# Rework of engine assignment (edge zeroing, window-shift DMAs, output stores) and of the top-2 routing chain in the conv + LoRA-expert FFN kernel

A Trainium2 kernel in raw Bass, reviewed for correctness before it was run.

## The reference

~~~python
import numpy as np
import jax
import jax.numpy as jnp
def _softmax(x, axis=-1):
    return jax.nn.softmax(x, axis=axis)
def _gelu(x):
    return jax.nn.gelu(x, approximate=True)
def _silu(x):
    return jax.nn.silu(x)
def _sigmoid(x):
    return jax.nn.sigmoid(x)
def _layernorm(x, axis=-1, eps=1e-05):
    m = jnp.mean(x, axis=axis, keepdims=True)
    v = jnp.var(x, axis=axis, keepdims=True)
    return (x - m) / jnp.sqrt(v + eps)
def _scatter_add(tgt, idx, src, axis=0):
    return tgt.at[idx].add(src)
def _segment_sum(src, seg, n):
    return jax.ops.segment_sum(src, seg, n)
kernel_name = 'mk_adaln_ffn_d1_seqx_r8_70fc4b'
def setup_inputs(seed: int=0):
    np.random.seed(seed)
    _w = jnp.asarray
    def _rec_inputs():
        import jax
        import jax.numpy as jnp
        _rk = jax.random.key(seed)
        x = -0.000125 + 0.9999 * jax.random.normal(jax.random.fold_in(_rk, 1), (64, 32, 512), jnp.float32)
        _lenS = 32 - jax.random.randint(jax.random.fold_in(_rk, 7), (64,), 0, max(1, 32 // 4) + 1, jnp.int32)
        _lenS2 = 32 - jax.random.randint(jax.random.fold_in(_rk, 8), (64,), 0, max(1, 32 // 4) + 1, jnp.int32)
        cond_128 = 0.0061147 + 1.02565 * jax.random.normal(jax.random.fold_in(_rk, 11), (64, 128), jnp.float32)
        fside_S_0 = -0.022604 + 0.987366 * jax.random.normal(jax.random.fold_in(_rk, 12), (32,), jnp.float32)
        return (x, cond_128, fside_S_0)
    x, cond_128, fside_S_0 = _rec_inputs()
    def _L0_cond_setup():
        import jax, jax.numpy as jnp
        import numpy as np
        from jax import lax
        N, C_IN, L = (32, 32, 512)
        C_OUT, K, GROUPS = (32, 9, 4)
        C_DIM, PAD, STRIDE = (128, 4, 1)
        key = jax.random.key(seed)
        k1, k2, k3, k4, k5 = jax.random.split(key, 5)
        x = jax.random.normal(k1, (N, C_IN, L), dtype=jnp.float32)
        c = jax.random.normal(k2, (N, C_DIM), dtype=jnp.float32)
        weight = jax.random.normal(k3, (C_OUT, C_IN // GROUPS, K), dtype=jnp.float32)
        c_weight = jax.random.normal(k4, (C_OUT, C_DIM), dtype=jnp.float32)
        bias = jax.random.normal(k5, (C_OUT,), dtype=jnp.float32)
        return {'x': x, 'c': c, 'weight': weight, 'c_weight': c_weight, 'bias': bias}
    _L0_cond_all = _L0_cond_setup()
    _L0_cond_in = {k: v for k, v in _L0_cond_all.items() if k in ('weight', 'c_weight')}
    del _L0_cond_all
    def _L0_ffn_setup():
        import jax, jax.numpy as jnp
        import numpy as np
        BATCH, TOK, DIM, OUT = (4, 256, 512, 512)
        E, R, TOP_K = (8, 16, 2)
        SCALING = 16.0 / R
        key = jax.random.key(seed)
        ks = jax.random.split(key, 6)
        return {'x': jax.random.normal(ks[0], (BATCH, TOK, DIM), dtype=jnp.float32), 'W_base': jax.random.normal(ks[1], (OUT, DIM), dtype=jnp.float32) / np.sqrt(DIM), 'b_base': jax.random.normal(ks[2], (OUT,), dtype=jnp.float32) * 0.01, 'W_gate': jax.random.normal(ks[3], (E, DIM), dtype=jnp.float32) * 0.01, 'A': jax.random.normal(ks[4], (E, R, DIM), dtype=jnp.float32) / np.sqrt(DIM), 'B': jax.random.normal(ks[5], (OUT, OUT // OUT * R * 0 + R), dtype=jnp.float32)[None].repeat(E, 0) * 0.0 + jax.random.normal(ks[5], (E, OUT, R), dtype=jnp.float32) * 0.02}
    _L0_ffn_all = _L0_ffn_setup()
    _L0_ffn_in = {k: v for k, v in _L0_ffn_all.items() if k in ('W_base', 'b_base', 'W_gate', 'A', 'B')}
    del _L0_ffn_all
    return {'x': x, 'cond_128': cond_128, 'fside_S_0': fside_S_0, 'L0_cond_weight': _L0_cond_in['weight'], 'L0_cond_c_weight': _L0_cond_in['c_weight'], 'L0_ffn_W_base': _L0_ffn_in['W_base'], 'L0_ffn_b_base': _L0_ffn_in['b_base'], 'L0_ffn_W_gate': _L0_ffn_in['W_gate'], 'L0_ffn_A': _L0_ffn_in['A'], 'L0_ffn_B': _L0_ffn_in['B']}
def reference(x, cond_128, fside_S_0, L0_cond_weight, L0_cond_c_weight, L0_ffn_W_base, L0_ffn_b_base, L0_ffn_W_gate, L0_ffn_A, L0_ffn_B):
    import jax
    import jax.numpy as jnp
    def _L0_cond_ref(x, c, weight, c_weight, bias):
        import jax, jax.numpy as jnp
        import numpy as np
        from jax import lax
        N, C_IN, L = (32, 32, 512)
        C_OUT, K, GROUPS = (32, 9, 4)
        C_DIM, PAD, STRIDE = (128, 4, 1)
        out = lax.conv_general_dilated(x, weight, window_strides=(STRIDE,), padding=[(PAD, PAD)], dimension_numbers=('NCH', 'OIH', 'NCH'), feature_group_count=GROUPS)
        ctx = jnp.einsum('nd,od->no', c, c_weight)
        out = out + ctx[:, :, None] + bias[None, :, None]
        return out
    def _L0_ffn_ref(x, W_base, b_base, W_gate, A, B):
        import jax, jax.numpy as jnp
        import numpy as np
        BATCH, TOK, DIM, OUT = (4, 256, 512, 512)
        E, R, TOP_K = (8, 16, 2)
        SCALING = 16.0 / R
        result = jnp.einsum('bnd,od->bno', x, W_base) + b_base
        logits = jnp.einsum('bnd,ed->bne', x, W_gate)
        probs = jax.nn.softmax(logits.astype(jnp.float32), axis=-1)
        top_p, top_i = jax.lax.top_k(probs, TOP_K)
        top_p = top_p / jnp.sum(top_p, axis=-1, keepdims=True)
        top_p = top_p.astype(x.dtype)
        route_w = jnp.sum(jax.nn.one_hot(top_i, E, dtype=x.dtype) * top_p[..., None], axis=-2)
        h = jnp.einsum('bnd,erd->bner', x, A)
        hw = h * route_w[..., None]
        delta = jnp.einsum('bner,eor->bno', hw, B)
        return result + delta * SCALING
    x = x + _L0_ffn_ref(_L0_cond_ref(x, cond_128, L0_cond_weight, L0_cond_c_weight, fside_S_0), L0_ffn_W_base, L0_ffn_b_base, L0_ffn_W_gate, L0_ffn_A, L0_ffn_B)
    return x
_drawn_inputs = setup_inputs
def setup_inputs(seed=0):
    import zlib
    import numpy as np
    out = dict(_drawn_inputs(seed))
    spreads = {}
    factors = {'L0_ffn_b_base': 64.0}
    for name, (base, spread) in spreads.items():
        noise = np.random.default_rng([zlib.crc32(name.encode()), seed]).standard_normal(out[name].shape)
        drawn = base * np.exp(spread * noise) if base else spread * noise
        out[name] = jnp.asarray(drawn.astype(out[name].dtype))
    for name, factor in factors.items():
        out[name] = (out[name] * factor).astype(out[name].dtype)
    return out
~~~

## The kernel before

This version failed with a data race:

~~~text
RaceCondition: Serialization hazard (Pool instruction with Q7 core 0 writing SBUF partitions 32-47 then Pool instruction with Q7 core 2 writing SBUF partitions 32-47): the earlier instruction is Pool instruction #8 and engine Pool is only synchronized with Pool instructions through #4 when the current instruction issues; two Q7 cores both reading, or both writing, the same 16 SBUF partitions at the same time can corrupt data and hang the Pool engine (seen on trn2 hardware). Make the Pool engine wait for the earlier instruction's completion before it issues the current one.
Earlier instruction:
I-135 :  PL Memset out=[dt.float32@win1_set+66689:[[2080, 32], [130, 16]]] mode=Const constant=0  update:S[pads_zero]++1
Current instruction:
I-136 :  PL Memset out=[dt.float32@ident_set:[[128, 128], [1, 128]]] mode=Const constant=0  update:S[ident_step]++1
~~~

~~~python
from contextlib import ExitStack
import concourse.bass as bass
from concourse import mybir
ALU = mybir.AluOpType
ACT = mybir.ActivationFunctionType
AX = mybir.AxisListType
F32 = mybir.dt.float32
P = 128
def build(nc, x, cond, bias, conv_w, ctx_w, w_base, b_base, w_gate, lora_a, lora_b, out):
    N, CH, L = x.shape
    _, CG, TAPS = conv_w.shape
    G = CH // CG
    COND = cond.shape[1]
    OUT = w_base.shape[0]
    E, R, _ = lora_a.shape
    ER = E * R
    PH = 4
    Q = L // PH
    T = P // CH
    TG = T * G
    TILES = N // T
    BLK = (PH + TAPS - 1) // PH
    ROWS = PH * CG
    QP = Q + 2
    OB = OUT // P
    PADW = PH * BLK + PH
    NOBODY = -1.0
    assert (Q, T, BLK, ROWS, E, ER, COND, OUT) == (P, 4, 3, 32, 8, P, P, 4 * P) and TILES % 2 == 0
    x_rows = x.rearrange("n c l -> (n c) l").rearrange("(k tg c) l -> k c tg l", tg=TG, c=CG)
    out_rows = out.rearrange("n c l -> (n c) l").rearrange("(k tg c) l -> k c tg l", tg=TG, c=CG)
    with ExitStack() as ctx:
        def sb(name, shape):
            return ctx.enter_context(nc.sbuf_tensor(name, shape, F32))
        def sem(name):
            return ctx.enter_context(nc.semaphore(name))
        def pair(name):
            return [sem(f"{name}_even"), sem(f"{name}_odd")]
        x_sb = sb("x_sb", [P, TILES, L])
        x_ph = [sb(f"x_ph{r}", [P, PH, Q]) for r in range(2)]
        win = [sb(f"win{r}", [P, TG * QP]) for r in range(2)]
        conv_sb = [sb(f"conv_sb{r}", [P, T, Q]) for r in range(2)]
        c_T = [sb(f"c_T{r}", [P, PH, P]) for r in range(2)]
        hw = [sb(f"hw{r}", [P, ER]) for r in range(2)]
        hw_T = [sb(f"hw_T{r}", [P, P]) for r in range(2)]
        out_sb = [sb(f"out_sb{r}", [P, OUT]) for r in range(2)]
        neg_max = sb("neg_max", [P, 1])
        expo = sb("expo", [P, E])
        total = sb("total", [P, 1])
        inv_total = sb("inv_total", [P, 1])
        probs = sb("probs", [P, 2 * E])
        ranked = sb("ranked", [P, E])
        top2 = sb("top2", [P, E])
        rest = sb("rest", [P, 2 * E])
        chosen = sb("chosen", [P, E])
        chosen_sum = sb("chosen_sum", [P, 1])
        inv_chosen = sb("inv_chosen", [P, 1])
        ident = sb("ident", [P, P])
        ones = sb("ones", [1, N])
        b_bc = sb("b_bc", [P, OUT])
        w_nat = sb("w_nat", [P, OB, L])
        a_nat = sb("a_nat", [P, L])
        gate_nat = sb("gate_nat", [E, L])
        b_nat = sb("b_nat", [P, OB, E, R])
        cond_nat = sb("cond_nat", [N, COND])
        ctxw_nat = sb("ctxw_nat", [CH, COND])
        bias_rep = sb("bias_rep", [1, G, PH, CG])
        taps_nat = sb("taps_nat", [CH, CG, TAPS])
        taps_pad = sb("taps_pad", [CH, CG, PADW])
        taps_win = sb("taps_win", [CH, BLK, PH, PH, CG])
        taps_T = sb("taps_T", [ROWS, BLK, PH, CH])
        conv_lhs = sb("conv_lhs", [P, G, PH, CG])
        w_T = sb("w_T", [P, PH, OUT])
        ag_T = sb("ag_T", [P, PH, ER + E])
        b_T = sb("b_T", [P, OUT])
        cond_T = sb("cond_T", [COND, N])
        ctxw_rep = sb("ctxw_rep", [COND, G, PH, CG])
        ctx_T = sb("ctx_T", [P, N])
        bank = [ctx.enter_context(nc.psum_tensor(f"bank{i}", [P, 512], F32)) for i in range(8)]
        conv_ps, trans_ps, low_ps, y_ps = bank[0:2], bank[2:4], bank[4:6], bank[6:8]
        H = slice(0, ER)
        LOGITS = slice(ER, ER + E)
        HW_T = slice(2 * P, 3 * P)
        x_loaded, shuffled, windowed, stored = pair("x_loaded"), pair("shuffled"), pair("windowed"), pair("stored")
        w_loaded, a_loaded, gate_loaded, b_loaded = sem("w_loaded"), sem("a_loaded"), sem("gate_loaded"), sem("b_loaded")
        ctx_loaded, taps_loaded, bb_loaded = sem("ctx_loaded"), sem("taps_loaded"), sem("bb_loaded")
        ident_step, pads_zero, preset = sem("ident_step"), sem("pads_zero"), sem("preset")
        taps_step, tap_order = sem("taps_step"), sem("tap_order")
        prep_done, prep_kept = sem("prep_done"), sem("prep_kept")
        by_phase, conv_done, conv_kept = sem("by_phase"), sem("conv_done"), sem("conv_kept")
        trans_done, c_T_ready = sem("trans_done"), sem("c_T_ready")
        low_done, exp_done, route_step, hw_ready = sem("low_done"), sem("exp_done"), sem("route_step"), sem("hw_ready")
        hw_trans_done, hw_T_ready = sem("hw_trans_done"), sem("hw_T_ready")
        y_done, out_ready, biased = sem("y_done"), sem("out_ready"), sem("biased")
        ROUTE_STEPS = 9
        block = ctx.enter_context(nc.Block())
        def tiles_in_pairs(eng, first, end, step):
            with eng.Fori(first // 2, end // 2) as half:
                step(2 * half, 0)
                step(2 * half + 1, 1)
        @block.sync
        def _(sp):
            def load_x(k, r):
                sp.dma_start(x_sb[:, k, :], x_rows[k]).then_inc(x_loaded[r], 16)
            def shuffle(k, r):
                for b in range(PH):
                    rows = win[r][ROWS + b * CG:ROWS + (b + 1) * CG, :].rearrange("c (tg j) -> c tg j", j=QP)
                    sp.dma_start(rows[:, :, 1:1 + Q], x_ph[r][:, b, :]).then_inc(shuffled[r], 16)
            def step(k, r, start=False, more=True):
                sp.wait_ge(by_phase, k + 1)
                if more:
                    load_x(k + 2, r)
                if not start:
                    sp.wait_ge(conv_done, k - 1)
                shuffle(k, r)
            load_x(0, 0)
            load_x(1, 1)
            sp.wait_ge(pads_zero, 1)
            step(0, 0, start=True)
            step(1, 1, start=True)
            tiles_in_pairs(sp, 2, TILES - 2, step)
            step(TILES - 2, 0, more=False)
            step(TILES - 1, 1, more=False)
        @block.gpsimd
        def _(pool):
            for r in range(2):
                edges = win[r][ROWS:2 * ROWS, :].rearrange("p (tg j) -> p tg j", j=QP)
                pool.memset(edges[:, :, 0:1], 0.0)
                last = pool.memset(edges[:, :, QP - 1:QP], 0.0)
            last.then_inc(pads_zero, 1)
            pool.memset(ident[:, :], 0.0).then_inc(ident_step, 1)
            pool.wait_ge(ident_step, 1)
            pool.affine_select(out=ident[:, :], in_=ident[:, :], compare_op=ALU.not_equal, fill=1.0, base=0,
                               pattern=[[-1, P]], channel_multiplier=1).then_inc(ident_step, 1)
            pool.memset(ones[:, :], 1.0).then_inc(preset, 1)
            def step(k, r, half, first=False):
                pool.wait_ge(shuffled[r], 16 * PH * (half + 1))
                pool.dma_start(win[r][0:ROWS, 1:], win[r][ROWS:2 * ROWS, :-1]).then_inc(windowed[r], 16)
                pool.dma_start(win[r][2 * ROWS:3 * ROWS, :-1], win[r][ROWS:2 * ROWS, 1:]).then_inc(windowed[r], 16)
                if first:
                    pool.wait_ge(bb_loaded, 16)
                pool.wait_ge(by_phase, k + 1)
                pool.tensor_tensor(x_sb[:, k, :], x_sb[:, k, :], b_bc[:, :], ALU.add).then_inc(biased, 1)
            step(0, 0, 0, first=True)
            step(1, 1, 0)
            with pool.Fori(1, TILES // 2) as half:
                step(2 * half, 0, half)
                step(2 * half + 1, 1, half)
        @block.tensor
        def _(pe):
            pe.wait_ge(ident_step, 2)
            pe.wait_ge(ctx_loaded, 48)
            pe.transpose(bank[0][:, 0:N], cond_nat[:, :], ident[0:N, 0:N])
            pe.transpose(bank[0][:, N:N + CH], ctxw_nat[:, :], ident[0:CH, 0:CH]).then_inc(prep_done, 1)
            pe.wait_ge(prep_kept, 1)
            pe.wait_ge(preset, 1)
            pe.matmul(bank[0][:, 0:N], ctxw_rep[:, :, :, :], cond_T[:, :], start=True, stop=False)
            pe.matmul(bank[0][:, 0:N], bias_rep[:, :, :, :], ones[:, :], start=False, stop=True).then_inc(prep_done, 1)
            w_ph = w_nat[:, :, :].rearrange("p ob (q ph) -> p ob q ph", ph=PH)
            a_ph = a_nat[:, :].rearrange("p (q ph) -> p q ph", ph=PH)
            gate_ph = gate_nat[:, :].rearrange("p (q ph) -> p q ph", ph=PH)
            pe.wait_ge(a_loaded, 16)
            for ph in range(PH):
                last = pe.transpose(bank[1][:, ph * P:(ph + 1) * P], a_ph[:, :, ph], ident[:, :])
            last.then_inc(prep_done, 1)
            pe.wait_ge(gate_loaded, 16)
            for ph in range(PH):
                last = pe.transpose(bank[2][:, ph * E:(ph + 1) * E], gate_ph[:, :, ph], ident[0:E, 0:E])
            last.then_inc(prep_done, 1)
            pe.wait_ge(w_loaded, 16)
            for ph in range(PH):
                for ob in range(OB):
                    last = pe.transpose(bank[3 + ph][:, ob * P:(ob + 1) * P], w_ph[:, ob, :, ph], ident[:, :])
                last.then_inc(prep_done, 1)
            pe.wait_ge(b_loaded, 16 * OB)
            for ob in range(OB):
                last = pe.transpose(bank[7][:, ob * P:(ob + 1) * P],
                                    b_nat[:, ob, :, :].rearrange("p e r -> p (e r)"), ident[:, :])
            last.then_inc(prep_done, 1)
            def convolve(k, r, half, early=False):
                pe.wait_ge(windowed[r], 32 * (half + 1))
                if not early:
                    pe.wait_ge(conv_kept, k - 1)
                rows = win[r][0:BLK * ROWS, :].rearrange("p (t g j) -> p t g j", g=G, j=QP)
                for g in range(G):
                    last = pe.matmul(conv_ps[r][g * 32:(g + 1) * 32, :], conv_lhs[0:BLK * ROWS, g, :, :],
                                     rows[:, :, g, 1:1 + Q], start=True, stop=True)
                last.then_inc(conv_done, 1)
            def transpose_c(k, r, early=False):
                pe.wait_ge(conv_kept, k + 1)
                if not early:
                    pe.wait_ge(c_T_ready, k - 1)
                for t in range(T):
                    last = pe.transpose(trans_ps[r][:, t * P:(t + 1) * P], conv_sb[r][:, t, :], ident[:, :])
                last.then_inc(trans_done, 1)
            def low_rank(k, r, early=False):
                pe.wait_ge(c_T_ready, k + 1)
                if not early:
                    pe.wait_ge(hw_T_ready, k - 1)
                for ph in range(PH):
                    last = pe.matmul(low_ps[r][:, 0:ER + E], c_T[r][:, ph, :], ag_T[:, ph, :],
                                     start=(ph == 0), stop=(ph == PH - 1))
                last.then_inc(low_done, 1)
            def base(k, r, early=False):
                if not early:
                    pe.wait_ge(out_ready, k - 1)
                for ph in range(PH):
                    pe.matmul(y_ps[r][:, :], c_T[r][:, ph, :], w_T[:, ph, :], start=(ph == 0), stop=False)
            def transpose_hw(k, r):
                pe.wait_ge(hw_ready, k + 1)
                pe.transpose(low_ps[r][:, HW_T], hw[r][:, :], ident[:, :]).then_inc(hw_trans_done, 1)
            def experts(k, r):
                pe.wait_ge(hw_T_ready, k + 1)
                pe.matmul(y_ps[r][:, :], hw_T[r][:, :], b_T[:, :], start=False, stop=True).then_inc(y_done, 1)
            def step(k, r, half, early=False, prev=True, has_next=True, has_conv=True):
                low_rank(k, r, early)
                if prev:
                    experts(k - 1, 1 - r)
                if has_next:
                    transpose_c(k + 1, 1 - r, early and r == 0)
                base(k, r, early)
                if has_conv:
                    convolve(k + 2, r, half + 1)
                transpose_hw(k, r)
            pe.wait_ge(taps_step, 3)
            pe.wait_ge(prep_kept, 9)
            convolve(0, 0, 0, early=True)
            convolve(1, 1, 0, early=True)
            transpose_c(0, 0, early=True)
            step(0, 0, 0, early=True, prev=False)
            step(1, 1, 0, early=True)
            with pe.Fori(1, TILES // 2 - 1) as half:
                step(2 * half, 0, half)
                step(2 * half + 1, 1, half)
            step(TILES - 2, 0, TILES // 2 - 1, has_conv=False)
            step(TILES - 1, 1, TILES // 2 - 1, has_next=False, has_conv=False)
            experts(TILES - 1, 1)
        @block.scalar
        def _(act):
            act.dma_start(taps_nat[:, :, :], conv_w).then_inc(taps_loaded, 16)
            act.dma_start(cond_nat[:, :], cond).then_inc(ctx_loaded, 16)
            act.dma_start(ctxw_nat[:, :], ctx_w).then_inc(ctx_loaded, 16)
            bias_src = bias.rearrange("(a g s o) -> a g s o", a=1, g=G, s=1).to_broadcast([1, G, PH, CG])
            act.dma_start(bias_rep[:, :, :, :], bias_src).then_inc(ctx_loaded, 16)
            act.dma_start(a_nat[:, :], lora_a.rearrange("e r l -> (e r) l")).then_inc(a_loaded, 16)
            act.dma_start(gate_nat[:, :], w_gate).then_inc(gate_loaded, 16)
            act.dma_start(w_nat[:, :, :], w_base.rearrange("(ob p) l -> p ob l", p=P)).then_inc(w_loaded, 16)
            act.dma_start(b_bc[:, :], b_base.rearrange("(a o) -> a o", a=1).to_broadcast([P, OUT])).then_inc(bb_loaded, 16)
            for ob in range(OB):
                act.dma_start(b_nat[:, ob, :, :],
                              lora_b[:, ob * P:(ob + 1) * P, :].rearrange("e p r -> p e r")).then_inc(b_loaded, 16)
            act.wait_ge(prep_done, 1)
            act.copy(cond_T[:, :], bank[0][:, 0:N])
            cw = bank[0][:, N:N + CH].rearrange("d (g s o) -> d g s o", g=G, s=1).to_broadcast([COND, G, PH, CG])
            act.copy(ctxw_rep[:, :, :, :], cw).then_inc(prep_kept, 1)
            act.wait_ge(prep_done, 2)
            act.copy(ctx_T[:, :], bank[0][:, 0:N]).then_inc(prep_kept, 1)
            act.wait_ge(prep_done, 3)
            act.copy(ag_T[:, :, 0:ER], bank[1][:, :].rearrange("q (ph e) -> q ph e", ph=PH)).then_inc(prep_kept, 1)
            act.wait_ge(prep_done, 4)
            act.copy(ag_T[:, :, ER:ER + E], bank[2][:, 0:PH * E].rearrange("q (ph e) -> q ph e", ph=PH)).then_inc(prep_kept, 1)
            for ph in range(PH):
                act.wait_ge(prep_done, 5 + ph)
                act.copy(w_T[:, ph, :], bank[3 + ph][:, :]).then_inc(prep_kept, 1)
            act.wait_ge(prep_done, 5 + PH)
            act.copy(b_T[:, :], bank[7][:, :]).then_inc(prep_kept, 1)
            def exponentials(k, r):
                act.wait_ge(route_step, ROUTE_STEPS * k + 1)
                act.activation(expo[:, :], low_ps[r][:, LOGITS], ACT.Exp, bias=neg_max[:, :],
                               accum_out=total[:, :]).then_inc(exp_done, 1)
            def keep_c_T(k, r):
                act.wait_ge(trans_done, k + 1)
                src = trans_ps[r][:, :].rearrange("q (tg ph o) -> q ph o tg", ph=PH, o=CG)
                act.copy(c_T[r][:, :, :].rearrange("q ph (o tg) -> q ph o tg", o=CG), src).then_inc(c_T_ready, 1)
            def keep_hw_T(k, r, early=False):
                act.wait_ge(hw_trans_done, k + 1)
                if not early:
                    act.wait_ge(y_done, k - 1)
                act.copy(hw_T[r][:, :], low_ps[r][:, HW_T]).then_inc(hw_T_ready, 1)
            def store(k, r):
                act.wait_ge(out_ready, k + 1)
                act.dma_start(out_rows[k], out_sb[r][:, :]).then_inc(stored[r], 16)
            def step(k, r, early=False, prev=True, has_next=True):
                exponentials(k, r)
                if has_next:
                    keep_c_T(k + 1, 1 - r)
                if prev:
                    store(k - 1, 1 - r)
                keep_hw_T(k, r, early)
            keep_c_T(0, 0)
            step(0, 0, early=True, prev=False)
            step(1, 1, early=True)
            tiles_in_pairs(act, 2, TILES - 2, step)
            step(TILES - 2, 0)
            step(TILES - 1, 1, has_next=False)
            store(TILES - 1, 1)
            for r in range(2):
                act.wait_ge(stored[r], 16 * TILES // 2)
        @block.vector
        def _(dve):
            def split_phases(k, r, half, early=False):
                dve.wait_ge(x_loaded[r], 16 * (half + 1))
                if not early:
                    dve.wait_ge(shuffled[r], 16 * PH * half)
                dve.tensor_copy(x_ph[r][:, :, :], x_sb[:, k, :].rearrange("p (q ph) -> p ph q", ph=PH)).then_inc(by_phase, 1)
            def keep_conv(k, r, early=False):
                dve.wait_ge(conv_done, k + 1)
                if not early:
                    dve.wait_ge(trans_done, k - 1)
                add = ctx_T[:, bass.ds(T * k, T)].unsqueeze(2).to_broadcast([P, T, Q])
                dve.tensor_tensor(conv_sb[r][:, :, :], conv_ps[r][:, :].rearrange("p (t q) -> p t q", t=T), add,
                                  ALU.add).then_inc(conv_kept, 1)
            def route(k, r, early=False):
                def done(ins, n):
                    ins.then_inc(route_step, 1)
                    dve.wait_ge(route_step, ROUTE_STEPS * k + n)
                dve.wait_ge(low_done, k + 1)
                dve.tensor_reduce(neg_max[:, :], low_ps[r][:, LOGITS], AX.X, ALU.max, negate=True).then_inc(route_step, 1)
                dve.wait_ge(exp_done, k + 1)
                done(dve.reciprocal(inv_total[:, :], total[:, :]), 2)
                done(dve.tensor_scalar(probs[:, 0:E], expo[:, :], inv_total[:, :], None, ALU.mult), 3)
                done(dve.max(ranked[:, :], probs[:, 0:E]), 4)
                dve.tensor_tensor(chosen_sum[:, :], ranked[:, 0:1], ranked[:, 1:2], ALU.add).then_inc(route_step, 1)
                done(dve.tensor_copy(top2[:, 0:2], ranked[:, 0:2]), 6)
                dve.match_replace(rest[:, :], top2[:, :], probs[:, :], 0.0).then_inc(route_step, 1)
                done(dve.reciprocal(inv_chosen[:, :], chosen_sum[:, :]), 8)
                done(dve.tensor_tensor(chosen[:, :], probs[:, 0:E], rest[:, 0:E], ALU.subtract), 9)
                if not early:
                    dve.wait_ge(hw_trans_done, k - 1)
                dve.scalar_tensor_tensor(
                    out=hw[r][:, :].rearrange("p (e r) -> p e r", e=E),
                    in0=low_ps[r][:, H].rearrange("p (e r) -> p e r", e=E), scalar=inv_chosen[:, :],
                    in1=chosen[:, :].unsqueeze(2).to_broadcast([P, E, R]), op0=ALU.mult, op1=ALU.mult).then_inc(hw_ready, 1)
            def finish(k, r, half, early=False):
                dve.wait_ge(y_done, k + 1)
                dve.wait_ge(biased, k + 1)
                if not early:
                    dve.wait_ge(stored[r], 16 * half)
                dve.tensor_tensor(out_sb[r][:, :], y_ps[r][:, :], x_sb[:, k, :], ALU.add).then_inc(out_ready, 1)
            def step(k, r, half, early=False, early_finish=False, prev=True, has_next=True, has_x=True):
                if has_next:
                    keep_conv(k + 1, 1 - r, early and r == 0)
                route(k, r, early)
                if prev:
                    finish(k - 1, 1 - r, half - 1 + r, early or early_finish)
                if has_x:
                    split_phases(k + 4, r, half + 2)
            dve.memset(taps_pad[:, :, :], 0.0).then_inc(taps_step, 1)
            dve.memset(probs[:, :], NOBODY).then_inc(taps_step, 1)
            dve.memset(top2[:, :], NOBODY)
            split_phases(0, 0, 0, early=True)
            split_phases(1, 1, 0, early=True)
            dve.wait_ge(taps_loaded, 16)
            dve.wait_ge(taps_step, 2)
            dve.tensor_copy(taps_pad[:, :, PH - 1:PH - 1 + TAPS], taps_nat[:, :, :]).then_inc(tap_order, 1)
            dve.wait_ge(tap_order, 1)
            for ph in range(PH):
                src = taps_pad[:, :, PH - 1 - ph:PH - 1 - ph + BLK * PH].rearrange("o c (a b) -> o a b c", a=BLK)
                last = dve.tensor_copy(taps_win[:, :, ph, :, :], src)
            last.then_inc(tap_order, 1)
            dve.wait_ge(tap_order, 2)
            dve.transpose(taps_T[:, :, :, :].rearrange("p a h o -> p (a h o)"),
                          taps_win[:, :, :, :, :].rearrange("o a h b c -> o (a h b c)")).then_inc(tap_order, 1)
            dve.wait_ge(tap_order, 3)
            for a in range(BLK):
                src = taps_T[:, a, :, :].rearrange("p h (g o) -> p g h o", g=G)
                last = dve.tensor_copy(conv_lhs[a * ROWS:(a + 1) * ROWS, :, :, :], src)
            last.then_inc(taps_step, 1)
            split_phases(2, 0, 1)
            split_phases(3, 1, 1)
            dve.wait_ge(prep_kept, 2)
            keep_conv(0, 0, early=True)
            step(0, 0, 0, early=True, prev=False)
            step(1, 1, 0, early=True)
            step(2, 0, 1, early_finish=True)
            step(3, 1, 1)
            with dve.Fori(2, TILES // 2 - 2) as half:
                step(2 * half, 0, half)
                step(2 * half + 1, 1, half)
            step(TILES - 4, 0, TILES // 2 - 2, has_x=False)
            step(TILES - 3, 1, TILES // 2 - 2, has_x=False)
            step(TILES - 2, 0, TILES // 2 - 1, has_x=False)
            step(TILES - 1, 1, TILES // 2 - 1, has_next=False, has_x=False)
            finish(TILES - 1, 1, TILES // 2 - 1)
_INS = ["x", "cond_128", "fside_S_0", "L0_cond_weight", "L0_cond_c_weight", "L0_ffn_W_base", "L0_ffn_b_base",
        "L0_ffn_W_gate", "L0_ffn_A", "L0_ffn_B"]
def kernel(**inputs):
    import numpy as _np
    import concourse.bacc as _bacc
    from concourse.bass_utils import run_bass_kernel_spmd as _run
    nc = _bacc.Bacc("TRN2", target_bir_lowering=False, num_devices=1)
    arrays, args = {}, []
    for name in _INS:
        a = _np.ascontiguousarray(inputs[name])
        arrays[f"in_{name}_dram"] = a
        args.append(nc.dram_tensor(f"in_{name}_dram", a.shape, mybir.dt.from_np(a.dtype), kind="ExternalInput").ap())
    shape = inputs["x"].shape
    args.append(nc.dram_tensor("out_0_dram", shape, F32, kind="ExternalOutput").ap())
    build(nc, *args)
    r = _run(nc, [arrays], core_ids=[0])
    return r.results[0]["out_0_dram"]
~~~

## The change

The change takes everything off GpSimd except the identity, the ones row and the bias add. VectorE zeroes the window edges, ScalarE's queue issues the two window shifts, and SyncE stores results five tiles late so that it does not stall on them. Every remaining Pool instruction before the bias loop is followed by a wait. Routing now ranks raw logits copied from PSUM, so the ranking overlaps the exponential. A not-equal mask marks the top two, and one fused multiply yields both the chosen weights and their sum.

~~~diff
--- before.py
+++ after.py
@@ -23,9 +23,11 @@
     ROWS = PH * CG
     QP = Q + 2
     OB = OUT // P
     PADW = PH * BLK + PH
-    NOBODY = -1.0
+    NOBODY = -3.0e38
+    TAKEN = 3.0e38
+    STORE_LAG = 5
     assert (Q, T, BLK, ROWS, E, ER, COND, OUT) == (P, 4, 3, 32, 8, P, P, 4 * P) and TILES % 2 == 0
     x_rows = x.rearrange("n c l -> (n c) l").rearrange("(k tg c) l -> k c tg l", tg=TG, c=CG)
     out_rows = out.rearrange("n c l -> (n c) l").rearrange("(k tg c) l -> k c tg l", tg=TG, c=CG)
     with ExitStack() as ctx:
@@ -46,12 +48,13 @@
         neg_max = sb("neg_max", [P, 1])
         expo = sb("expo", [P, E])
         total = sb("total", [P, 1])
         inv_total = sb("inv_total", [P, 1])
-        probs = sb("probs", [P, 2 * E])
+        logits = sb("logits", [P, 2 * E])
         ranked = sb("ranked", [P, E])
         top2 = sb("top2", [P, E])
         rest = sb("rest", [P, 2 * E])
+        is_chosen = sb("is_chosen", [P, E])
         chosen = sb("chosen", [P, E])
         chosen_sum = sb("chosen_sum", [P, 1])
         inv_chosen = sb("inv_chosen", [P, 1])
         ident = sb("ident", [P, P])
@@ -104,48 +107,45 @@
             def shuffle(k, r):
                 for b in range(PH):
                     rows = win[r][ROWS + b * CG:ROWS + (b + 1) * CG, :].rearrange("c (tg j) -> c tg j", j=QP)
                     sp.dma_start(rows[:, :, 1:1 + Q], x_ph[r][:, b, :]).then_inc(shuffled[r], 16)
-            def step(k, r, start=False, more=True):
+            def store(k, r):
+                sp.wait_ge(out_ready, k + 1)
+                sp.dma_start(out_rows[k], out_sb[r][:, :]).then_inc(stored[r], 16)
+            def step(k, r, early=False, has_store=True, more=True):
                 sp.wait_ge(by_phase, k + 1)
                 if more:
                     load_x(k + 2, r)
-                if not start:
+                if has_store:
+                    store(k - STORE_LAG, (r - STORE_LAG) % 2)
+                if not early:
                     sp.wait_ge(conv_done, k - 1)
                 shuffle(k, r)
             load_x(0, 0)
             load_x(1, 1)
             sp.wait_ge(pads_zero, 1)
-            step(0, 0, start=True)
-            step(1, 1, start=True)
-            tiles_in_pairs(sp, 2, TILES - 2, step)
+            for k in range(STORE_LAG + 1):
+                step(k, k % 2, early=k < 2, has_store=k >= STORE_LAG)
+            tiles_in_pairs(sp, STORE_LAG + 1, TILES - 2, step)
             step(TILES - 2, 0, more=False)
             step(TILES - 1, 1, more=False)
+            for k in range(TILES - STORE_LAG, TILES):
+                store(k, k % 2)
+            for r in range(2):
+                sp.wait_ge(stored[r], 16 * TILES // 2)
         @block.gpsimd
         def _(pool):
-            for r in range(2):
-                edges = win[r][ROWS:2 * ROWS, :].rearrange("p (tg j) -> p tg j", j=QP)
-                pool.memset(edges[:, :, 0:1], 0.0)
-                last = pool.memset(edges[:, :, QP - 1:QP], 0.0)
-            last.then_inc(pads_zero, 1)
             pool.memset(ident[:, :], 0.0).then_inc(ident_step, 1)
             pool.wait_ge(ident_step, 1)
             pool.affine_select(out=ident[:, :], in_=ident[:, :], compare_op=ALU.not_equal, fill=1.0, base=0,
                                pattern=[[-1, P]], channel_multiplier=1).then_inc(ident_step, 1)
+            pool.wait_ge(ident_step, 2)
             pool.memset(ones[:, :], 1.0).then_inc(preset, 1)
-            def step(k, r, half, first=False):
-                pool.wait_ge(shuffled[r], 16 * PH * (half + 1))
-                pool.dma_start(win[r][0:ROWS, 1:], win[r][ROWS:2 * ROWS, :-1]).then_inc(windowed[r], 16)
-                pool.dma_start(win[r][2 * ROWS:3 * ROWS, :-1], win[r][ROWS:2 * ROWS, 1:]).then_inc(windowed[r], 16)
-                if first:
-                    pool.wait_ge(bb_loaded, 16)
+            pool.wait_ge(preset, 1)
+            pool.wait_ge(bb_loaded, 16)
+            with pool.Fori(0, TILES) as k:
                 pool.wait_ge(by_phase, k + 1)
                 pool.tensor_tensor(x_sb[:, k, :], x_sb[:, k, :], b_bc[:, :], ALU.add).then_inc(biased, 1)
-            step(0, 0, 0, first=True)
-            step(1, 1, 0)
-            with pool.Fori(1, TILES // 2) as half:
-                step(2 * half, 0, half)
-                step(2 * half + 1, 1, half)
         @block.tensor
         def _(pe):
             pe.wait_ge(ident_step, 2)
             pe.wait_ge(ctx_loaded, 48)
@@ -247,8 +247,14 @@
             act.dma_start(b_bc[:, :], b_base.rearrange("(a o) -> a o", a=1).to_broadcast([P, OUT])).then_inc(bb_loaded, 16)
             for ob in range(OB):
                 act.dma_start(b_nat[:, ob, :, :],
                               lora_b[:, ob * P:(ob + 1) * P, :].rearrange("e p r -> p e r")).then_inc(b_loaded, 16)
+            def shift_window(k, r, half):
+                act.wait_ge(shuffled[r], 16 * PH * (half + 1))
+                act.dma_start(win[r][0:ROWS, 1:], win[r][ROWS:2 * ROWS, :-1]).then_inc(windowed[r], 16)
+                act.dma_start(win[r][2 * ROWS:3 * ROWS, :-1], win[r][ROWS:2 * ROWS, 1:]).then_inc(windowed[r], 16)
+            shift_window(0, 0, 0)
+            shift_window(1, 1, 0)
             act.wait_ge(prep_done, 1)
             act.copy(cond_T[:, :], bank[0][:, 0:N])
             cw = bank[0][:, N:N + CH].rearrange("d (g s o) -> d g s o", g=G, s=1).to_broadcast([COND, G, PH, CG])
             act.copy(ctxw_rep[:, :, :, :], cw).then_inc(prep_kept, 1)
@@ -263,9 +269,9 @@
                 act.copy(w_T[:, ph, :], bank[3 + ph][:, :]).then_inc(prep_kept, 1)
             act.wait_ge(prep_done, 5 + PH)
             act.copy(b_T[:, :], bank[7][:, :]).then_inc(prep_kept, 1)
             def exponentials(k, r):
-                act.wait_ge(route_step, ROUTE_STEPS * k + 1)
+                act.wait_ge(route_step, ROUTE_STEPS * k + 2)
                 act.activation(expo[:, :], low_ps[r][:, LOGITS], ACT.Exp, bias=neg_max[:, :],
                                accum_out=total[:, :]).then_inc(exp_done, 1)
             def keep_c_T(k, r):
                 act.wait_ge(trans_done, k + 1)
@@ -275,27 +281,23 @@
                 act.wait_ge(hw_trans_done, k + 1)
                 if not early:
                     act.wait_ge(y_done, k - 1)
                 act.copy(hw_T[r][:, :], low_ps[r][:, HW_T]).then_inc(hw_T_ready, 1)
-            def store(k, r):
-                act.wait_ge(out_ready, k + 1)
-                act.dma_start(out_rows[k], out_sb[r][:, :]).then_inc(stored[r], 16)
-            def step(k, r, early=False, prev=True, has_next=True):
+            def step(k, r, half, early=False, has_next=True, has_conv=True):
                 exponentials(k, r)
+                if has_conv:
+                    shift_window(k + 2, r, half + 1)
                 if has_next:
                     keep_c_T(k + 1, 1 - r)
-                if prev:
-                    store(k - 1, 1 - r)
                 keep_hw_T(k, r, early)
             keep_c_T(0, 0)
-            step(0, 0, early=True, prev=False)
-            step(1, 1, early=True)
-            tiles_in_pairs(act, 2, TILES - 2, step)
-            step(TILES - 2, 0)
-            step(TILES - 1, 1, has_next=False)
-            store(TILES - 1, 1)
-            for r in range(2):
-                act.wait_ge(stored[r], 16 * TILES // 2)
+            step(0, 0, 0, early=True)
+            step(1, 1, 0, early=True)
+            with act.Fori(1, TILES // 2 - 1) as half:
+                step(2 * half, 0, half)
+                step(2 * half + 1, 1, half)
+            step(TILES - 2, 0, TILES // 2 - 1, has_conv=False)
+            step(TILES - 1, 1, TILES // 2 - 1, has_next=False, has_conv=False)
         @block.vector
         def _(dve):
             def split_phases(k, r, half, early=False):
                 dve.wait_ge(x_loaded[r], 16 * (half + 1))
@@ -309,22 +311,32 @@
                 add = ctx_T[:, bass.ds(T * k, T)].unsqueeze(2).to_broadcast([P, T, Q])
                 dve.tensor_tensor(conv_sb[r][:, :, :], conv_ps[r][:, :].rearrange("p (t q) -> p t q", t=T), add,
                                   ALU.add).then_inc(conv_kept, 1)
             def route(k, r, early=False):
-                def done(ins, n):
+                def step_done(n):
+                    dve.wait_ge(route_step, ROUTE_STEPS * k + n)
+                def did(ins):
                     ins.then_inc(route_step, 1)
-                    dve.wait_ge(route_step, ROUTE_STEPS * k + n)
                 dve.wait_ge(low_done, k + 1)
-                dve.tensor_reduce(neg_max[:, :], low_ps[r][:, LOGITS], AX.X, ALU.max, negate=True).then_inc(route_step, 1)
+                did(dve.tensor_copy(logits[:, 0:E], low_ps[r][:, LOGITS]))
+                step_done(1)
+                did(dve.tensor_reduce(neg_max[:, :], logits[:, 0:E], AX.X, ALU.max, negate=True))
+                did(dve.max(ranked[:, :], logits[:, 0:E]))
+                step_done(3)
+                did(dve.tensor_copy(top2[:, 0:2], ranked[:, 0:2]))
                 dve.wait_ge(exp_done, k + 1)
-                done(dve.reciprocal(inv_total[:, :], total[:, :]), 2)
-                done(dve.tensor_scalar(probs[:, 0:E], expo[:, :], inv_total[:, :], None, ALU.mult), 3)
-                done(dve.max(ranked[:, :], probs[:, 0:E]), 4)
-                dve.tensor_tensor(chosen_sum[:, :], ranked[:, 0:1], ranked[:, 1:2], ALU.add).then_inc(route_step, 1)
-                done(dve.tensor_copy(top2[:, 0:2], ranked[:, 0:2]), 6)
-                dve.match_replace(rest[:, :], top2[:, :], probs[:, :], 0.0).then_inc(route_step, 1)
-                done(dve.reciprocal(inv_chosen[:, :], chosen_sum[:, :]), 8)
-                done(dve.tensor_tensor(chosen[:, :], probs[:, 0:E], rest[:, 0:E], ALU.subtract), 9)
+                step_done(4)
+                did(dve.reciprocal(inv_total[:, :], total[:, :]))
+                did(dve.match_replace(rest[:, :], top2[:, :], logits[:, :], TAKEN))
+                step_done(6)
+                did(dve.tensor_tensor(is_chosen[:, :], logits[:, 0:E], rest[:, 0:E], ALU.not_equal))
+                step_done(7)
+                did(dve.scalar_tensor_tensor(out=chosen[:, :], in0=expo[:, :], scalar=inv_total[:, :],
+                                             in1=is_chosen[:, :], op0=ALU.mult, op1=ALU.mult,
+                                             accum_out=chosen_sum[:, :]))
+                step_done(8)
+                did(dve.reciprocal(inv_chosen[:, :], chosen_sum[:, :]))
+                step_done(9)
                 if not early:
                     dve.wait_ge(hw_trans_done, k - 1)
                 dve.scalar_tensor_tensor(
                     out=hw[r][:, :].rearrange("p (e r) -> p e r", e=E),
@@ -343,10 +355,15 @@
                 if prev:
                     finish(k - 1, 1 - r, half - 1 + r, early or early_finish)
                 if has_x:
                     split_phases(k + 4, r, half + 2)
+            for r in range(2):
+                edges = win[r][ROWS:2 * ROWS, :].rearrange("p (tg j) -> p tg j", j=QP)
+                dve.memset(edges[:, :, 0:1], 0.0)
+                last = dve.memset(edges[:, :, QP - 1:QP], 0.0)
+            last.then_inc(pads_zero, 1)
             dve.memset(taps_pad[:, :, :], 0.0).then_inc(taps_step, 1)
-            dve.memset(probs[:, :], NOBODY).then_inc(taps_step, 1)
+            dve.memset(logits[:, :], NOBODY).then_inc(taps_step, 1)
             dve.memset(top2[:, :], NOBODY)
             split_phases(0, 0, 0, early=True)
             split_phases(1, 1, 0, early=True)
             dve.wait_ge(taps_loaded, 16)
~~~

## The check

The check is the build for the chip, then a run in the instruction-level simulator with its race detector on. The run must end, and the outputs must be finite and agree with the reference within bounds. The ways it can end:

A. it passes
B. a data race: two accesses to the same memory (SBUF, PSUM or DRAM) that nothing orders, a PSUM bank conflict among them
C. a semaphore race: a wait that different increments can meet, or an increment or clear that is not ordered with a wait and can change what the wait sees
D. deadlock or hang: instructions wait on each other for ever, whether the build finds the cycle, the simulator stops, or the run times out
E. NaN or inf turns up in an output or on the way
F. wrong values: finite, but they differ from the reference by more than the check allows
G. a read of memory that was never written or still holds another tile's data, or an access out of bounds
H. the build refuses the kernel: no space, an operand or instruction that the hardware rules do not allow, or a check of the builder such as low-precision accumulation
I. the chip stops the program with an error

## The review, before the run

**Pool ordering.** The memset, `affine_select` and `ones` memset are each followed by a wait (`ident_step` 1 and 2, `preset` 1). Every remaining Pool instruction starts at partition 0, so a given Q7 core always serves the same partitions. The old hazard came from memsets starting at partition 32, and those now run on VectorE. The 16-trip loop waits `by_phase, k + 1`, so the in-place add follows the phase split's read of `x_sb[:, k, :]`.

**Window buffers.**
- Edges: VectorE memsets, then `pads_zero`. SP waits for it before any shuffle, and ScalarE waits `shuffled`, so the shift DMAs are ordered after the edges.
- Reuse: `shuffle(k)` waits `conv_done, k - 1`, so convolution k-2 is finished. That convolution had waited for both shifts (`32 * (half + 1)`).
- The outer blocks' unwritten corners (column 0 and column 2079) are never read, because the matmul takes `1:1 + Q`.
- `shuffled[r]` gains 64 per tile. The next four DMAs are issued only after ScalarE and VectorE have both passed the earlier total, so no partial sum can meet a wait.

**Stores.**
- SP stores tile 0 at step 5, tiles 1–8 in the loop (k = 6..13), 9 and 10 at steps 14 and 15, and 11–15 in the tail. That is 16 stores, eight per slot, matching `16 * TILES // 2` = 128.
- Slot parity `(r - STORE_LAG) % 2` is right: even k stores an odd tile.
- `finish` waits `stored[r] >= 16 * half`, so each slot has one store in flight.

**Deadlock.**
- SP step k needs `by_phase` k+1, `out_ready` k-4 and `conv_done` k-1. These come from VectorE step k-4 (`finish(k-5)` precedes `split_phases(k)`) and PE step k-4.
- VectorE step k needs the store of tile k-3. SP issues it in step k+2, which depends only on VectorE step k-2 and PE step k-2.
- PE `convolve(k+2)` needs ScalarE's shift in step k. It stands after the exponential and before `keep_hw_T`, which itself follows PE's transpose.
- At the start, `shift_window(0)` and `shift_window(1)` need only SP and VectorE work that does not depend on ScalarE's later preparation.
- No cycle was found in the prologue, the loops or the tails.

**Routing counts.** The `did` calls are copy 1, reduce 2, max 3, top2 4, reciprocal 5, match 6, mask 7, fused multiply 8, reciprocal 9. This equals `ROUTE_STEPS = 9`. ScalarE waits `9k + 2`, after both the PSUM copy and `neg_max`. Each VectorE read of a VectorE result has a wait on its producer or a later instruction. By the Trainium skill's VectorE page, program order alone does not make these reads safe. The previous tile's final use of `chosen` completes before `step_done(1)` of the next tile.

**PSUM.** VectorE copies logits before ScalarE reads the bank, and next reads `low_ps[r]` after `exp_done`. PE returns to it after `hw_ready`. The `conv_ps`, `trans_ps` and `y_ps` banks keep their back-pressure waits. Preparation banks are released by `prep_kept` 9 = 1+1+1+1+4+1.

**Values.**
- `logits` is 16 wide with a -3e38 tail. `top2` holds the two maxima and six -3e38 fillers, which match the tail rather than a logit.
- The replacement 3e38 is finite and never enters arithmetic, only `not_equal`.
- `chosen / chosen_sum` equals the renormalised top-2 probabilities, and SCALING is 1.
- Convolution tap index `4a + b - ph`, row order `(c tg)` and ctx order `(g ph o)` agree across shuffle, weights and output.
- Logit spread is about 3, so rounding flips of second against third place are unlikely over 2048 rows.

**Initialisation and space.** `top2` and `logits` are fully memset. Later `tap_order` waits cover the uncounted `top2` memset. The new tensors are tiny.

**Least trust.** The least certain place is `accum_out=chosen_sum[:, :]` on `scalar_tensor_tensor`. It must be accepted by the builder and must sum. A product would give zero and then an infinite reciprocal. Nothing shown exercises this form, although ScalarE's `accum_out=total` uses the same idiom. Much of the steady state also never ran before, because the earlier version stopped very early.

Chances: A 75%, B 5%, C 2%, D 4%, E 3%, F 4%, G 1%, H 5%, I 1%.

Forecast: A

## The result

The version passed the check.

## Why

The earlier version stopped on a Pool hazard: a memset on win1 starting at partition 32, followed by the `ident` memset with no wait between them. The message has core 0 writing partitions 32-47 in the first and core 2 writing them in the second. Both causes are gone. The edge memsets are now `dve.memset(edges[:, :, 0:1], 0.0)` and its partner. Every Pool operand left starts at partition 0, and `pool.wait_ge(ident_step, 2)` and `pool.wait_ge(preset, 1)` follow the `affine_select` and the `ones` memset. The run shown passes with the race detector on.

**Edges.** The shifts copy the zero columns into the outer blocks. The last of VectorE's edge memsets raises `pads_zero`. SP waits on it before any shuffle, and ScalarE's shift waits on `shuffled`. The memsets' place in VectorE's code matters as well. Had they stood after `dve.wait_ge(prep_kept, 2)`, ScalarE would sit in `shift_window(0, 0, 0)`, which comes before its first `prep_kept` increment. SP would sit at `pads_zero`, and VectorE would wait in `split_phases(2, 0, 1)` for SP's load and shuffle: a cycle (not run).

**Store lag.** SP's step k issues `store(k - STORE_LAG, ...)` before `shuffle(k, r)`. With a lag of 5 it waits for `out_ready` of k-4. That comes from `finish(k-5)` in VectorE's step k-4, the same step that later runs `split_phases(k)`, which SP has already waited for through `by_phase`. So the store adds no new dependency. In the other direction, VectorE's step k needs the store of tile k-3. SP issues it in step k+2, whose `by_phase` count comes from VectorE's step k-2.

Two slips show the margin (neither was run):
- With a lag of 1, SP's step 1 waits for `finish(0)`. In VectorE's step 1 that comes after `keep_conv(2)`, which needs the shuffle of tile 2. SP reaches that shuffle only in step 2.
- With a lag of 7, `finish(2)` in VectorE's step 3 waits for the store of tile 0. SP issues that in step 7, after waiting for `split_phases(7)`, which stands later in VectorE's step 3.

The totals are 16 stores, eight per slot. This meets `sp.wait_ge(stored[r], 16 * TILES // 2)` at 128.

**Routing.** There are nine `did` calls, equal to `ROUTE_STEPS = 9`. ScalarE's wait moved from `ROUTE_STEPS * k + 1` to `ROUTE_STEPS * k + 2`, because the PSUM copy became increment 1 and `neg_max` became increment 2. With the old `+ 1`, the exponential could read `neg_max` while VectorE writes it. Both reductions after the copy read `logits` in SBUF. VectorE is therefore off the `low_ps` bank until `exp_done` lets it return.

**Values.** The fillers in `top2` equal the -3.0e38 tail of `logits`, so they match there and not on a real logit. TAKEN reaches only `ALU.not_equal`. The sum comes from `accum_out=chosen_sum[:, :]`, which the code alone did not prove. The pass answers it for the simulator: a product over eight entries with six zeros would give an infinite reciprocal, and a total carried across tiles would give wrong weights.

**What the evidence does not settle.** The earlier run stopped at its first hazard, so nothing shows whether its routing or its placement of stores would have passed. No run leaves one part of the change out. Whether the change made the kernel faster is also not shown.

## On a chip

The Trainium skill's ScalarE activation page reports, for trn2, an exp error of up to 165 ULP measured on inputs in [1,2) and of up to 187 ULP computed from the tables over [-10,10], and nothing shown says whether the simulator reproduces it. By the code, this can touch the routing weights, and the output through them, but not the choice of experts, because the top two are ranked on raw logits. Nothing shown covers a chip run of this version or its timing.

## The review in hindsight

The forecast of A was right. The deciding steps were two. First, the Pool hazard was closed by its cause: "Every remaining Pool instruction starts at partition 0". This matches the core and partition numbers in the earlier message and does not lean only on the added waits. Second, the new store order was followed in both directions, SP needing VectorE's step k-4 and VectorE needing SP's step k+2. That is one place where a reordering of this kind can deadlock.

The routing recount, nine increments and the `9k + 2` wait, closed another new ordering.

The place given least trust, `accum_out` on `scalar_tensor_tensor`, was a fair doubt. No line shown states what that operand accumulates, so the text shown could not settle it before the run.

One small gap: the deadlock part showed that a lag of 5 works, but did not say how far the lag can move before it fails. Counting lags 1 and 7 in the same way gives cycles at both.

## What to carry to other kernels

When a store moves onto a queue that also feeds the pipeline, follow its wait both ways: which step of the producer it needs, and which step of the producer needs it back through the buffer's reuse. When an instruction is added at the front of a counted chain, recount every wait on that semaphore, those on other engines included. On Pool, compare the operands' start partitions in every two instructions that have no completion wait between them: in the failed run, two memsets with different start partitions put two Q7 cores on the same partitions, and the tool asked for a wait on the earlier one's completion.

